# A change to a kernel

A Trainium2 kernel in raw Bass. Each change is traced through the code before it is run; then its result is given, and at the end why.

## The inputs

From the reference program:

~~~python
kernel_name = 'mk_flamingo_gated_d2_seqx_r4_da77c8'
~~~

The reference program's inputs, by name, type and shape:

~~~text
x: float32 [4, 512, 512]
fside_BxS2xS2_0: float32 [4, 512, 512]
ctx_1024: float32 [4, 512, 256]
fside_BxSx2_0: float32 [4, 512, 2]
g_xattn: float32 [2]
g_ffn: float32 [2]
L0_ffn_gate_w: float32 [8, 512]
L0_ffn_gate_b: float32 [8]
L0_ffn_W1: float32 [8, 256, 512]
L0_ffn_W2: float32 [8, 512, 256]
L0_ffn_W3: float32 [8, 256, 512]
L0_ffn_Ws1: float32 [256, 512]
L0_ffn_Ws2: float32 [512, 256]
L0_ffn_Ws3: float32 [256, 512]
L1_xattn_Wq: float32 [512, 512]
L1_xattn_Wkv: float32 [256, 1024]
L1_xattn_Wout: float32 [512, 512]
L1_xattn_bout: float32 [512]
L1_ffn_router_w: float32 [8, 512]
L1_ffn_w1: float32 [8, 512, 128]
L1_ffn_w2: float32 [8, 128, 512]
L1_ffn_w3: float32 [8, 512, 128]
~~~

## The kernel

This version passes the check below. Parts that the changes do not touch are left out, as marked.

~~~python
import math
from contextlib import ExitStack, contextmanager
import numpy as np
import concourse.bass as bass
from concourse import mybir
P = 128
F32 = mybir.dt.float32
BF16 = mybir.dt.bfloat16
F16 = mybir.dt.float16
I32 = mybir.dt.int32
U32 = mybir.dt.uint32
ALU = mybir.AluOpType
# ... lines 13 to 19 left out
HEAD = 16
# ... lines 21 to 30 left out
def signals(nc, prefix):
# ... lines 32 to 36 left out
    with nc.Block() as block:
        @block.gpsimd
        def _(pool):
            pool.dma_reset()
            numbers = sorted(one.num for one in held)
# ... lines 42 to 47 left out
    for one in held:
        nc.release_semaphore(one)
def flamingo_gated_stack(nc, x, fside_sq, ctx, fside_pos, g_xattn, g_ffn, gate_w, gate_b, W1, W2, W3,
                         Ws1, Ws2, Ws3, Wq, Wkv, Wout, bout, router_w, w1, w2, w3, out):
    NB, S, D = x.shape
    TB = S // P
    NT = NB * TB
    DC = D // P
    with ExitStack() as top:
        X = top.enter_context(nc.sbuf_tensor("X", [P, NT, D], F32))
# ... lines 58 to 66 left out
        before = top.enter_context(nc.sbuf_tensor("before", [P, P], BF16))
        ones_b = top.enter_context(nc.sbuf_tensor("ones_b", [P, P], BF16))
        l0_xattn(nc, X, PS, identf, identb, tg, ln_eps, before, ones_b, x, fside_sq, ctx, g_xattn, g_ffn, fside_pos, Wkv, tables, k_raw, v_dram)
# ... lines 70 to 72 left out
        l0_ffn(nc, X, PS, identf, tg, ln_eps, before, ones_b, gate_w, gate_b, W1, W2, W3, Ws1, Ws2, Ws3, k_raw, tables, k_parts,
# ... lines 74 to 76 left out
        l1_ffn(nc, X, PS, identf, identb, tg, ln_eps, before, ones_b, router_w, w1, w2, w3, out)
def l0_xattn(nc, X, PS, identf, identb, tg, ln_eps, before, ones_b, x, fside_sq, ctx, g_xattn, g_ffn, fside_pos, Wkv,
             tables_dram, k_raw, v_dram):
    NB, S, D = x.shape
    TB, DC = S // P, D // P
    I0 = ctx.shape[2]
    IC = I0 // P
    with ExitStack() as s:
        def sb(name, shape, dt=F32):
            return s.enter_context(nc.sbuf_tensor(name, shape, dt))
# ... lines 87 to 126 left out
        xh = sb("xh", [P, TB, D])
# ... lines 128 to 130 left out
        mv = sb("mv", [P, TB, 2])
        sd = sb("sd", [P, TB])
        rstd = sb("rstd", [P, TB])
# ... lines 134 to 138 left out
        up = Linear("_up", D, xh, guw, (0, 4, 0, 1, 2, 6, 4))
# ... lines 140 to 164 left out
        def _(sp):
# ... lines 166 to 172 left out
            with sp.Fori(1, NB) as b:
                sp.wait_ge(up.scales_ready, b)
                sp.dma_start(guw[:], fside_v[bass.ds(b, 1)].rearrange("a p t d -> p (a t) d")).then_inc(up.w_loaded, 16)
                side.sync_load(sp, b)
                sp.wait_ge(down.scales_ready, b)
                sp.dma_start(dw[:], ctx_v[bass.ds(b, 1)].rearrange("a p t d -> p (a t) d")).then_inc(down.w_loaded, 16)
# ... lines 179 to 182 left out
        def _(pool):
# ... lines 184 to 190 left out
            pool.memset(before[:], 1.0).then_inc(counting_ready, 1)
            pool.memset(ones_b[:], 1.0).then_inc(counting_ready, 1)
            pool.wait_ge(counting_ready, 2)
            pool.affine_select(out=before[:], in_=before[:], compare_op=ALU.is_gt, fill=0.0, base=0,
                               pattern=[[1, P]], channel_multiplier=-1).then_inc(counting_ready, 1)
            side.pool(pool)
        def pe_linear(pe, b, L, slots, first):
            pe.wait_ge(L.w_loaded, (b + 1) * 16)
            if L is down:
# ... lines 200 to 207 left out
            if L is up and not first:
# ... lines 209 to 214 left out
            for col, bank in ((L.rs_col, L.brs), (L.s_col, L.bs)):
                for c in range(L.kc):
                    last = nc.tensor.transpose(PS[:, bank, c * P:(c + 1) * P], col[:, c:c + 1].to_broadcast([P, P]), identf[:])
# ... lines 218 to 220 left out
            for c in range(4):
                last = nc.tensor.transpose(PS[:, L.bwsc, c * P:(c + 1) * P],
                                           L.scale[:, 4 + c:5 + c].to_broadcast([P, P]), identf[:])
# ... lines 224 to 267 left out
        def _(act):
# ... lines 269 to 272 left out
            def root(b):
                act.wait_ge(var_ready, b + 1)
                nc.scalar.activation(sd[:], mv[:, :, 1], ACT.Sqrt, bias=ln_eps[:]).then_inc(sd_ready, 1)
# ... lines 276 to 287 left out
        def vector_scales(v, b, L, ch, meanwhile=(None, None)):
# ... lines 289 to 305 left out
            ch.step(nc.vector.tensor_tensor(L.ws[:], L.w[:], PS[:, L.bs, 0:L.k].unsqueeze(1).to_broadcast([P, 4, L.k]), ALU.mult))
# ... lines 307 to 312 left out
            ch.step(nc.vector.tensor_tensor(L.xs[:], L.x[:], PS[:, L.brs, 0:L.k].unsqueeze(1).to_broadcast([P, 4, L.k]), ALU.mult))
# ... lines 314 to 320 left out
            nc.vector.tensor_scalar(L.wq[:], L.ws[:], ROUNDER, None, ALU.subtract).then_inc(L.wq_ready, 1)
# ... lines 322 to 325 left out
            nc.vector.tensor_scalar(L.xq[:], L.xs[:], ROUNDER, None, ALU.subtract).then_inc(L.xq_ready, 1)
# ... lines 327 to 335 left out
        def _(v):
            v.wait_ge(x_loaded[0], 16)
            STATS, SCALES, Y = TB + 1, 16, TB - 1
            def rows(b, t):
                return X[:, bass.ds(b * TB + t, 1), :].rearrange("p a d -> p (a d)")
            def norm_steps(b):
# ... lines 342 to 345 left out
                def normalize():
                    ch.wait()
                    v.nop(nofuse=True)
                    for t in range(TB):
                        last = nc.vector.bn_aggr(mv[:, t, :], stats[:, t, :])
                    last.then_inc(var_ready, 1)
                    v.wait_ge(sd_ready, b + 1)
                    ch.step(nc.vector.reciprocal(rstd[:], sd[:]))
                    ch.wait()
                    for t in range(TB):
                        last = nc.vector.tensor_scalar(xh[:, t, :], rows(b, t), mv[:, t, 0:1], rstd[:, t:t + 1],
                                                       ALU.subtract, ALU.mult)
                    last.then_inc(up.x_ready, 1)
                return stats_of_rows, normalize
            def batch(b, first, last):
                ch = Chain(v, steps, b * (2 * SCALES + Y))
                xb = X[:, bass.ds(b * TB, TB), :]
# ... lines 363 to 368 left out
                for t in range(TB):
                    v.wait_ge(silu_ready, b * TB + t + 1)
                    one = nc.vector.tensor_tensor(a[:, t, :], silu_g[:, t, :], hs[:, t, I0:], ALU.mult)
                one.then_inc(down.x_ready, 1)
                v.wait_ge(down.x_ready, b + 1)
                vector_scales(v, b, down, ch, (None, None) if last else norm_steps(b + 1))
                for t in range(TB):
                    v.wait_ge(down.product_done, b * TB + t + 1)
                    one = nc.vector.scalar_tensor_tensor(y[:, t, :], PS[:, t, :], down.scale[:, t:t + 1], down.wsc_row[:],
                                                         ALU.mult, ALU.mult)
                    if t < TB - 1:
                        ch.step(one)
                one.then_inc(y_ready, 1)
# ... lines 382 to 398 left out
class Weights:
# ... lines 400 to 402 left out
        self.E, self.I, self.D = W1_d.shape
# ... lines 404 to 413 left out
    def sync(self, sp):
        for n, (w1, w3, w2) in enumerate(self.sources):
# ... lines 416 to 422 left out
    def tensor(self, pe, f):
# ... lines 424 to 432 left out
        for m, block in enumerate(blocks):
# ... lines 434 to 441 left out
def moe_front(nc, X, PS, identf, ln_eps, moe, router_w, before, ones_b, gate_b, softmax_first, weights, pos,
              tile_set, token_of, xn_dram, shared=None, load_weights=None):
    NB, TB = moe.NT // 4, 4
    D = X.shape[2]
    DC, E, I, IC = D // P, moe.E, moe.I, moe.IC
    with ExitStack() as s:
        def sb(name, shape, dt=F32):
            return s.enter_context(nc.sbuf_tensor(f"{moe.name}r_{name}", shape, dt))
        sem = s.enter_context(signals(nc, f"{moe.name}_"))
        xh = sb("xh", [P, TB, D])
        xe = xh if moe.dt == F32 else sb("xe", [P, TB, D], moe.dt)
        xT = [sb(f"xT{k}", [P, DC, TB * P]) for k in range(2)]
        stats = sb("stats", [P, TB, 6])
        mv = sb("mv", [P, TB, 2])
        sd = sb("sd", [P, TB])
        rstd = sb("rstd", [P, TB])
# ... lines 458 to 472 left out
        xh_ready = sem("xh_ready")
        xe_ready = sem("xe_ready") if moe.dt != F32 else xh_ready
# ... lines 475 to 483 left out
        router = Router(nc, sb, sem, PS[:, 4, :], moe, before, ones_b, logits, gate_b_row, softmax_first, weights, pos,
                        tile_set, token_of, xh[:].rearrange("p t d -> p (t d)").bitcast(F16))
# ... lines 486 to 525 left out
        def _(sp):
            sp.dma_start(rw[0:E, :], router_w).then_inc(rw_loaded, 16)
            if gate_b is not None:
# ... lines 529 to 537 left out
        def _(v):
            ch = Chain(v, steps)
            def norm(b):
# ... lines 541 to 543 left out
                for t in range(TB):
                    last = nc.vector.bn_aggr(mv[:, t, :], stats[:, t, :])
                last.then_inc(var_ready, 1)
                v.wait_ge(sd_ready, b + 1)
                ch.step(nc.vector.reciprocal(rstd[:], sd[:]))
# ... lines 549 to 553 left out
                for t in range(TB):
                    last = nc.vector.tensor_scalar(xh[:, t, :], X[:, b * TB + t, :],
                                                   mv[:, t, 0:1], rstd[:, t:t + 1], ALU.subtract, ALU.mult)
                last.then_inc(xh_ready, 1)
                if moe.dt != F32:
                    v.wait_ge(xh_ready, b + 1)
                    if b:
                        v.wait_ge(xn_stored, b * 16)
                    nc.vector.tensor_copy(xe[:], xh[:]).then_inc(xe_ready, 1)
            def add(b):
                for j in range(b * TB, (b + 1) * TB):
                    v.wait_ge(z_ready, j + 1)
                    nc.vector.tensor_tensor(X[:, j, :], X[:, j, :], Z[j % TB][:], ALU.add).then_inc(added, 1)
# ... lines 567 to 575 left out
            v.wait_ge(xh_ready, NB)
# ... lines 577 to 580 left out
            if gate_b is not None:
# ... lines 582 to 590 left out
        def _(act):
# ... lines 592 to 597 left out
            def root(b):
                act.wait_ge(var_ready, b + 1)
                nc.scalar.activation(sd[:], mv[:, :, 1], ACT.Sqrt, bias=ln_eps[:]).then_inc(sd_ready, 1)
# ... lines 601 to 658 left out
        def _(pe):
# ... lines 660 to 667 left out
            def turn(b):
                pe.wait_ge(xh_ready, b + 1)
# ... lines 670 to 673 left out
                for c in range(DC):
                    for t in range(TB):
                        last = nc.tensor.transpose(PS[:, c, t * P:(t + 1) * P], xh[:, t, c * P:(c + 1) * P], identf[:])
# ... lines 677 to 715 left out
class Router:
    def __init__(self, nc, sb, sem, bank, moe, before, ones_b, logits, gate_b_row, softmax_first, weights, pos,
                 tile_set, token_of, onehot):
        self.nc, self.bank, self.moe, self.before, self.ones_b, self.logits = nc, bank, moe, before, ones_b, logits
# ... lines 720 to 764 left out
        self.upto, self.front, self.full = (one[:].rearrange("p t e -> p (t e)").rearrange("p (e t) -> p e t", t=NT)
                                            for one in (self.rank, self.score, self.is_top))
# ... lines 767 to 779 left out
        last = [(k, t) for k in range(2) for t in range(self.moe.NT)][-1]
# ... lines 781 to 796 left out
    def tensor(self, pe):
# ... lines 798 to 800 left out
        self.nc.tensor.matmul(self.bank[:, 0:n], self.before[:], m, start=True, stop=True)
        self.nc.tensor.matmul(self.bank[:, n:2 * n], self.ones_b[:], m, start=True, stop=True).then_inc(self.ranks_done, 1)
    def vector(self, v):
# ... lines 804 to 808 left out
        def over_e(col):
            return col.unsqueeze(2).to_broadcast(self.by_tile)
        def over_t(row):
            return row.unsqueeze(1).to_broadcast(self.by_tile)
        def over_tiles(col):
            return col.unsqueeze(2).to_broadcast([P, E, NT])
        v.wait_ge(self.iotas_ready, 6)
        choice = self.logits
        if self.softmax_first:
            do(nc.vector.tensor_reduce(self.top[:, 0, :], self.logits[:], AX.X, ALU.max))
            nc.vector.tensor_tensor(self.rank[:], self.logits[:], over_e(self.top[:, 0, :]), ALU.subtract).then_inc(self.shifted, 1)
# ... lines 820 to 835 left out
        if self.softmax_first:
            do(nc.vector.tensor_tensor(self.prod, self.mask[:], self.score[:].unsqueeze(1).to_broadcast([P, 2, NT, E]), ALU.mult))
            do(nc.vector.tensor_reduce(self.weights[:], self.prod, AX.X, ALU.add))
        else:
            v.wait_ge(self.mask_ready, 1)
            nc.vector.tensor_tensor(self.first[:], self.top[:, 1, :], self.top[:, 0, :], ALU.subtract).then_inc(self.shifted, 1)
# ... lines 842 to 849 left out
        do(nc.vector.tensor_tensor(self.front[:], self.upto[:], self.tile_total[:], ALU.subtract))
        do(nc.vector.tensor_copy(self.start[:], self.front[:, :, 0]))
        do(nc.vector.tensor_tensor(self.count[:], self.upto[:, :, NT - 1], self.start[:], ALU.subtract))
        do(nc.vector.tensor_tensor(self.front[:], self.front[:], over_tiles(self.start[:]), ALU.subtract))
        do(nc.vector.tensor_tensor(self.full[:], over_tiles(self.count[:]), self.thresholds[:].unsqueeze(1).to_broadcast([P, E, NT]), ALU.is_gt))
        do(nc.vector.tensor_reduce(self.tiles_of[:], self.full[:], AX.X, ALU.add))
        do(nc.vector.tensor_tensor_scan(self.tiles_upto[:], self.zero[:, 0, 0:E], self.tiles_of[:], 0.0, ALU.add, ALU.add))
        do(nc.vector.tensor_tensor(self.shift[:], self.tiles_upto[:], self.tiles_of[:], ALU.subtract))
# ... lines 858 to 860 left out
        do(nc.vector.tensor_tensor(self.prod, self.mask[:], self.slot[:].unsqueeze(1).to_broadcast([P, 2, NT, E]), ALU.mult))
# ... lines 862 to 865 left out
        do(nc.vector.tensor_tensor(self.tile_f[:], self.posf[:], self.part_f[:], ALU.subtract))
        do(nc.vector.tensor_scalar(self.tile_f[:], self.tile_f[:], 1.0 / P, None, ALU.mult))
        for k in range(2):
            ch.step(nc.vector.tensor_tensor(self.in_tile[:, k], self.tile_f[:, k].unsqueeze(2).to_broadcast([P, NT, R]),
                                            self.tile_iota[:].unsqueeze(1).to_broadcast([P, NT, R]), ALU.is_equal))
        ch.wait()
        for k in range(2):
            ch.step(nc.vector.tensor_tensor(self.in_tile[:, k], self.in_tile[:, k],
                                            self.token_id[:].unsqueeze(2).to_broadcast([P, NT, R]), ALU.mult))
            ch.step(nc.vector.tensor_tensor(self.at_part[:, k], self.part_f[:, k].unsqueeze(2).to_broadcast([P, NT, P]),
                                            self.column[:].unsqueeze(1).to_broadcast([P, NT, P]), ALU.is_equal))
        ch.wait()
        nc.vector.tensor_copy(self.pos[:], self.posf[:]).then_inc(self.slots_ready, 1)
        do(nc.vector.tensor_tensor(self.past, self.tile_iota[:].unsqueeze(2).to_broadcast([P, R, E - 1]),
                                   self.tiles_upto[:, 0:E - 1].unsqueeze(1).to_broadcast([P, R, E - 1]), ALU.is_ge))
# ... lines 881 to 884 left out
class KeyRotation:
# ... lines 886 to 898 left out
        self.cut = sem("k_cut")
        self.parts_stored = [sem(f"k_parts_stored{k}") for k in range(2)]
        self.steps = sem("k_steps")
    def at(self, group, turn, lag):
        half = turn // 2 - lag
        batch, chunk = group + half // self.DC, half % self.DC
        number = batch * self.DC + chunk
        if isinstance(number, int) and not 0 <= number < self.units:
            return None
        return number, batch, chunk
    def sync_start(self, sp):
        sp.dma_start(self.tab[:], self.tables_dram.rearrange("b p k s -> p b k s")).then_inc(self.tab_loaded, 16)
    def sync(self, sp, group, turn):
        if turn % 2:
            return
        unit = self.at(group, turn, 0)
        if unit:
# ... lines 916 to 918 left out
            sp.dma_start(self.raw[k][:, 0, :], self.k_raw[bass.ds(m, 1)].rearrange("a p s -> p (a s)")).then_inc(self.raw_loaded[k], 16)
        unit = self.at(group, turn, self.LAG + 1)
        if unit:
            m, b, c = unit
            sp.wait_ge(self.cut, m + 1)
            sp.dma_start(self.k_parts[bass.ds(b, 1), :, c * P:(c + 1) * P, :].rearrange("a i p s -> p (a i) s"),
# ... lines 925 to 928 left out
    def vector(self, v, group, turn):
        unit = self.at(group, turn, self.LAG)
# ... lines 931 to 936 left out
        if turn % 2 == 0:
# ... lines 938 to 943 left out
            ch.step(nv.tensor_tensor(raw, raw, self.tab[:, bass.ds(b, 1), 0, :], ALU.mult))
            ch.step(nv.tensor_tensor(swapped, swapped, self.tab[:, bass.ds(b, 1), 1, :], ALU.mult))
            ch.wait()
            ch.step(nv.tensor_tensor(raw, raw, swapped, ALU.add))
        else:
# ... lines 949 to 954 left out
            ch.step(nv.tensor_tensor(raw, raw, parts[:, 0:1, :], ALU.subtract))
# ... lines 956 to 958 left out
            nv.tensor_tensor(parts[:, 2:3, :], raw, parts[:, 1:2, :], ALU.subtract).then_inc(self.cut, 1)
def expert_tiles(nc, PS, ident, moe, W13, W2, tile_set, token_of, xn_dram, y_dram, keys):
    I, IC, T, dt = moe.I, moe.IC, moe.tiles, moe.dt
    D = xn_dram.shape[1]
    DC = D // P
    U = UNROLL
    with ExitStack() as s:
        def sb(name, shape, dt=F32):
            return s.enter_context(nc.sbuf_tensor(f"{moe.name}_{name}", shape, dt))
# ... lines 968 to 991 left out
        def pipelined(eng, stages, beside=None):
            deepest = max(lag for _, lag in stages)
            G = 2 * U
            def turn(group, i, when):
                if beside:
                    beside(group, i)
                for fn, lag in stages:
                    if when(lag):
# ... lines 1000 to 1014 left out
        def _(pool):
            def gather(j, k):
# ... lines 1017 to 1019 left out
                pool.tensor_copy(idx[:, k:k + 1], token_of[:, bass.ds(j, 1)]).then_inc(idx_ready, 1)
                pool.wait_ge(idx_ready, j + 1)
                pool.nop(nofuse=True)
                pool.indirect_dma_start(out=G[k][:], out_offset=None, in_=xn_dram,
                                        in_offset=bass.IndirectOffsetOnAxis(ap=idx[:, k:k + 1].bitcast(U32), axis=0)).then_inc(gathered[k], 16)
            pipelined(pool, [(gather, 0)])
        @block.tensor
        def _(pe):
# ... lines 1028 to 1037 left out
            expert = [bass.RuntimeValue.of_register_unchecked(one).with_bounds(min_val=0, max_val=moe.E - 1) for one in number]
            def read_expert(j, k):
                pe.reg_load(number[k], tile_set[0:1, bass.ds(j, 1)])
            def up(j, k):
# ... lines 1042 to 1045 left out
                for c in range(DC):
                    last = nc.tensor.matmul(PS[:, 2 + k % 2, 0:2 * I], GT[k][:, c, :],
                                            W13[:, bass.ds(e, 1), c, :].rearrange("p a n -> p (a n)"), start=(c == 0), stop=(c == DC - 1))
# ... lines 1049 to 1057 left out
            def down(j, k):
# ... lines 1059 to 1062 left out
                for c in range(IC):
                    last = nc.tensor.matmul(PS[:, 6 + k % 2, :], HT[k][:, c, :],
                                            W2[:, bass.ds(e, 1), c, :].rearrange("p a n -> p (a n)"), start=(c == 0), stop=(c == IC - 1))
                last.then_inc(y_done, 1)
            pipelined(pe, [(turn_x, 0), (up, 1), (turn_h, th), (down, th + 1), (read_expert, 0)])
            for one in number:
                pe.free_register(one)
# ... lines 1070 to 1103 left out
        def _(sp):
            def store(j, k):
                sp.wait_ge(y_ready, j + 1)
                sp.dma_start(y_v[bass.ds(j, 1)].rearrange("a p d -> p (a d)"), Y[k][:]).then_inc(y_stored[k], 16)
# ... lines 1108 to 1112 left out
class Combine:
    def __init__(self, nc, sb, sem, X, dt, weights, pos, tgate, y_dram, ring, homes=()):
        self.nc, self.X, self.weights, self.pos, self.tgate, self.y_dram, self.ring = nc, X, weights, pos, tgate, y_dram, ring
        self.NT, D = X.shape[1], X.shape[2]
# ... lines 1117 to 1123 left out
    def pool(self, pool, t):
# ... lines 1125 to 1127 left out
        for k in range(2):
            pool.indirect_dma_start(out=self.rows[r][k], out_offset=None, in_=self.y_dram,
                                    in_offset=bass.IndirectOffsetOnAxis(ap=self.pos[:, k, t:t + 1].bitcast(U32), axis=0),
# ... lines 1131 to 1141 left out
def combine_and_store(nc, X, moe, weights, pos, tgate, y_dram, out):
    NT = moe.NT
    with ExitStack() as s:
        def sb(name, shape, dt=F32):
            return s.enter_context(nc.sbuf_tensor(f"{moe.name}c_{name}", shape, dt))
# ... lines 1147 to 1168 left out
def l0_ffn(nc, X, PS, identf, tg, ln_eps, before, ones_b, gate_w, gate_b, W1, W2, W3, Ws1, Ws2, Ws3,
           k_raw, tables_dram, k_parts, weights, pos, ys):
    E, I, D = W1.shape
    NT = X.shape[1]
    moe = l0_moe(NT, E, I)
    with ExitStack() as s:
        def sb(name, shape, dt=F32):
            return s.enter_context(nc.sbuf_tensor(f"f0_{name}", shape, dt))
# ... lines 1177 to 1181 left out
        moe_front(nc, X, PS, identf, ln_eps, moe, gate_w, before, ones_b, gate_b, True, weights, pos, tile_set, token_of, xn,
                  shared=(W13, W2T, tg[:, 2:3], (W1, W2, W3, Ws1, Ws2, Ws3)))
        expert_tiles(nc, PS, identf, moe, W13, W2T, tile_set, token_of, xn, ys, (k_raw, tables_dram, k_parts))
class SideJobs:
# ... lines 1186 to 1190 left out
    def __init__(self, nc, sb, sem, PS, identf, ctx, fside_pos, Wkv, tables_dram, k_raw, v_dram):
# ... lines 1192 to 1195 left out
        self.CC, self.TB, self.D = C // P, self.S // P, Wkv.shape[1] // 2
# ... lines 1197 to 1214 left out
        self.one = sb("one", [1, 1])
# ... lines 1216 to 1236 left out
    def sync_load(self, sp, b):
        sp.wait_ge(self.made, self.count(b - 1, "r", 0))
        sp.dma_start(self.cin[:], self.ctx_v[bass.ds(b, 1)].rearrange("a p t c -> p (a t) c")).then_inc(self.ctx_loaded, 16)
        sp.dma_start(self.pos[:], self.fside_pos[bass.ds(b, 1)]).then_inc(self.ctx_loaded, 16)
    def sync_store(self, sp, b):
        for c in range(self.DC):
            sp.wait_ge(self.taken, self.count(b, "k", c))
            sp.dma_start(self.k_raw[bass.ds(b * self.DC + c, 1)].rearrange("a p s -> p (a s)"), self.kf[:, c, :]).then_inc(self.k_stored, 16)
        for t in range(self.TB):
            sp.wait_ge(self.taken, self.count(b, "v", t))
            sp.dma_start(self.v_dram[bass.ds(b, 1), :, :, t, :].rearrange("a c p n -> p (a c) n"),
# ... lines 1248 to 1252 left out
    def tensor_start(self, pe):
        nc = self.nc
        pe.wait_ge(self.rows_ready, self.NPOS + 1 + self.NPOS + 4 + 2 + 2)
        nc.tensor.matmul(self.bank[:, 0:1], self.freq_row[:], self.one[:], start=True, stop=True)
        nc.tensor.matmul(self.bank[:, 1:2], self.sign_row[:], self.one[:], start=True, stop=True).then_inc(self.cols_done, 1)
# ... lines 1258 to 1309 left out
    def pool(self, pool):
# ... lines 1311 to 1313 left out
        fills = [(self.coord[0][:], 0.0), (self.coord[1][:], 0.0), (self.one[:], 1.0)]
# ... lines 1315 to 1326 left out
        def batch(b, first):
# ... lines 1328 to 1336 left out
            for k, quarter in ((0, 0.25), (1, 0.0)):
                rest = self.rest[:, k, :]
                do(g.tensor_scalar(self.turns[:], self.ang[:], 1 / (2 * math.pi), quarter, ALU.mult, ALU.add))
                do(g.tensor_scalar(self.turns[:], self.turns[:], ROUNDER, ROUNDER, ALU.add, ALU.subtract))
# ... lines 1341 to 1355 left out
            pool.dma_start(self.tables_dram[bass.ds(b, 1)].rearrange("a p k s -> p (a k) s"), self.tab[:]).then_inc(self.tab_stored, 16)
# ... lines 1357 to 1360 left out
def rotate_and_cut(eng, ch, src, swapped, turned, tab, n, parts, ready):
    cos = tab[:, 0, :].unsqueeze(1).to_broadcast([P, n, 512])
    sin = tab[:, 1, :].unsqueeze(1).to_broadcast([P, n, 512])
# ... lines 1364 to 1371 left out
    ch.step(eng.tensor_tensor(turned, turned, parts[0], ALU.subtract))
# ... lines 1373 to 1376 left out
    eng.tensor_tensor(parts[2], turned, parts[1], ALU.subtract).then_inc(ready, 1)
def attention(nc, X, PS, identf, identb, ones_b, tg, ln_eps, tgate, Wq, Wout, bout, tables_dram, k_parts, v_dram, routed):
    NT, D = X.shape[1], X.shape[2]
    NB, TB, DC, S = NT // 4, 4, D // P, 512
    HU = P // HEAD
# ... lines 1382 to 1384 left out
    FOUR = 4 * HEAD
    EVEN = [range(i * HEAD, (i + 1) * HEAD) for i in range(SLOTS)]
    ODD = [range(FOUR + i * HEAD, FOUR + (i + 1) * HEAD) for i in range(4)] + [range(i * HEAD, (i + 1) * HEAD) for i in range(2)]
    ROWS = (EVEN, ODD)
# ... lines 1389 to 1393 left out
    m_rows = nc.dram_tensor("a_m_rows", (NU, 3 * HU, S), BF16).ap()
    with ExitStack() as s:
        def sb(name, shape, dt=F32):
            return s.enter_context(nc.sbuf_tensor(f"a_{name}", shape, dt))
# ... lines 1398 to 1400 left out
        tbias = sb("tbias", [P, D])
        tab = [sb(f"tab{k}", [P, 2, S]) for k in range(1)]
        Q6 = [sb(f"Q6_{k}", [P, 2, HU // 2, S], BF16) for k in range(RING)]
        K6 = [sb(f"K6_{k}", [P, 2, HU // 2, S], BF16) for k in range(RING)]
        V = [sb(f"V{k}", [P, TB, HU, 2 * HEAD]) for k in range(RING)]
        E = [sb(f"E{k}", [P, 4, S]) for k in range(2)]
        xh = sb("xh", [P, TB, D])
        xT = sb("xT", [P, DC, S])
        stats = sb("stats", [P, TB, 6])
        mv = sb("mv", [P, TB, 2])
        sd = sb("sd", [P, TB])
        rstd = sb("rstd", [P, TB])
# ... lines 1413 to 1415 left out
        top = sb("top", [P, HU, TB])
        ntop = sb("ntop", [P, TB, HU])
        mcut = sb("mcut", [P, TB, 3, HU], BF16)
        mT = sb("mT", [3 * HU, S], BF16)
# ... lines 1420 to 1434 left out
        var_ready, sd_ready, xh_ready, bias_added = sem("var_ready"), sem("sd_ready"), sem("xh_ready"), sem("bias_added")
# ... lines 1436 to 1451 left out
        o_normed = sem("o_normed")
        a_turned = sem("a_turned")
        aT_ready = sem("aT_ready")
        projected = sem("projected")
        x_added = sem("x_added")
        x_turned = sem("x_turned")
        steps_norm, steps_rotate, steps_max, steps_out = sem("steps_norm"), sem("steps_rotate"), sem("steps_max"), sem("steps_out")
        def is_unit(b, c):
            return 0 <= 4 * b + c < NU
        def is_batch(b):
            return 0 <= b < NB
        def before(b, c, n):
            c -= n
            while c < 0:
                b, c = b - 1, c + DC
            while c >= DC:
                b, c = b + 1, c - DC
            return b, c
        def jobs(b, c, slot):
            found = []
            def add(when, kind, unit, extra=None):
                if when == slot and is_unit(*unit):
                    found.append((kind, unit, extra))
            if b == NB:
                add(3, "o", before(b, c, 1), 1)
                add(5, "a", before(b, c, 1))
                for t in range(TB):
                    for d in range(DC):
# ... lines 1480 to 1496 stand in the diff
                for c in range(DC):
                    turn(b, c)
            turn(NB, 0)
        def is_last_part(kind, extra):
            return {"q": lambda: extra == DC - 1, "p": lambda: extra[1] == DC - 1}.get(kind, lambda: True)()
        def bank_of(kind, unit, extra):
            return PS[:, (7, 4, 5, 0)[extra[0]], :] if kind == "p" and unit[0] == NB - 1 else PS[:, 7, :]
        def n_unit(unit, per=1):
            b, c = unit
# ... lines 1506 to 1513 stand in the diff
        def n_st(unit, step, h):
            b, c = unit
            return b * (DC * 32) + c * 32 + step * 4 + h + 1
        block = s.enter_context(nc.Block())
        def batch_to_norm(b, c):
            nb = {0: b + 1 if b == -1 else None, DC - 1: b + 2}.get(c)
            return nb if nb is not None and is_batch(nb) else None
        def tiles_to_add(b, c):
            if b == -1:
                return [TB + 2 * c, TB + 2 * c + 1]
            if b == 0:
                return [3 * TB + c]
            return []
        def is_first(unit, n=1):
            return 4 * unit[0] + unit[1] - n < 0
        @block.sync
        def _(sp):
            sp.dma_start(wq[:], Wq.rearrange("(c p) n -> p c n", p=P)).then_inc(w_loaded, 16)
            sp.dma_start(wo[:], Wout.rearrange("(c p) n -> p c n", p=P)).then_inc(w_loaded, 16)
            sp.dma_start(tbias[:], bout.partition_broadcast(P)).then_inc(w_loaded, 16)
            def turn(b, c):
                unit = before(b, c, -3)
                if not is_unit(*unit):
                    return
                k = unit[1]
                if unit[1] == 0:
                    if not is_first(unit):
                        sp.wait_ge(parts_ready, n_unit(unit) - 1)
                    sp.dma_start(tab[0][:], tables_dram[bass.ds(unit[0], 1)].rearrange("a p k s -> p (a k) s")).then_inc(tab_loaded, 16)
                if not is_first(unit, RING):
                    sp.wait_ge(pv_done, n_unit(unit, 8) - RING * 8)
                for i, part in enumerate(K_PART):
                    by_head = k_parts[bass.ds(unit[0], 1), part, k * P:(k + 1) * P, :].rearrange("a (h o d) s -> o d (a h) s", o=2, d=HEAD)
                    for o in range(2):
                        at = ROWS[o][i]
                        sp.dma_start(K6[k][at.start:at.stop, o], by_head[o]).then_inc(kv_loaded[k], 16)
                sp.dma_start(V[k][:].rearrange("p t h d -> p (t h d)"), v_dram[bass.ds(unit[0], 1), k].rearrange("a p t n -> p (a t n)")).then_inc(kv_loaded[k], 16)
                sp.wait_ge(parts_ready, n_unit(unit))
                u_q = q_parts[bass.ds(unit[0] * DC + k, 1)]
                sp.dma_start(u_q.rearrange("a i p s -> p (a i) s"), parts[:]).then_inc(q_stored, 16)
                sp.wait_ge(q_stored, n_unit(unit, 16))
                for i, part in enumerate(Q_PART):
                    by_head = q_parts[bass.ds(unit[0] * DC + k, 1), part].rearrange("a (h o d) s -> o d (a h) s", o=2, d=HEAD)
                    for o in range(2):
                        at = ROWS[o][i]
                        sp.dma_start(Q6[k][at.start:at.stop, o], by_head[o]).then_inc(q_loaded[k], 16)
            turns(sp, turn)
        @block.gpsimd
        def _(pool):
# ... lines 1563 to 1565 left out
            def turn(b, c):
                for t in tiles_to_add(b, c):
                    rows.pool(pool, t)
                q = before(b, c, -3)
# ... lines 1570 to 1576 left out
                unit = before(b, c, -1)
# ... lines 1578 to 1580 left out
                row = m_rows[bass.ds(unit[0] * DC + unit[1], 1)]
# ... lines 1582 to 1594 left out
        def _(pe):
            pe.wait_ge(w_loaded, 48)
            B = PS[:, 7, :]
            def do(kind, unit, extra):
                b, c = unit
                if kind == "x":
                    pe.wait_ge(xh_ready, b + 1)
                    for t in range(TB):
                        last = nc.tensor.transpose(B[:, t * P:(t + 1) * P], xh[:, t, extra * P:(extra + 1) * P], identf[:])
# ... lines 1604 to 1609 left out
                if kind == "m":
                    pe.wait_ge(mcut_ready, n_unit(unit))
                    for t in range(TB):
                        last = nc.tensor.transpose(PS[0:3 * HU, 7, t * 64:(t + 1) * 64].bitcast(BF16),
# ... lines 1614 to 1636 left out
            def turn(b, c):
                def slot(n):
                    for job in jobs(b, c, n):
                        kind, unit, extra = job
                        goes_on = {"q": lambda: extra > 0, "p": lambda: extra[1] > 0 or (unit[0] == NB - 1 and extra[0] > 0)}.get(kind, lambda: False)()
                        if prior[0] is not None and not goes_on:
# ... lines 1643 to 1659 left out
                def maxima(unit, h, pair):
# ... lines 1661 to 1671 left out
                    for o in range(2):
                        at = slice(o * FOUR, (o + 1) * FOUR)
                        last = nc.tensor.matmul(PS[:, 2 * pair + o, :], Q6[k][at, o, h // 2, t * P:(t + 1) * P], K6[k][at, o, h // 2, :],
# ... lines 1675 to 1688 left out
                for step in range(8):
# ... lines 1690 to 1692 left out
                    if step == 0:
                        values(before(b, c, 1), 7)
# ... lines 1695 to 1703 left out
        def _(act):
            for k in range(RING):
                nc.scalar.copy(K6[k][MAX_AT[0]:MAX_AT[0] + 3, 0].rearrange("p h s -> p (h s)"),
                               ones_b[MAX_AT[0]:MAX_AT[0] + 3, 0:1].to_broadcast([3, HU // 2 * S])).then_inc(ones_ready, 1)
                for buf in (Q6[k], K6[k]):
                    nc.scalar.activation(buf[MAX_AT[1]:FOUR, 1].rearrange("p h s -> p (h s)"),
                                         ones_b[MAX_AT[1]:FOUR, 0:1].to_broadcast([FOUR - MAX_AT[1], HU // 2 * S]), ACT.Copy, scale=0.0).then_inc(ones_ready, 1)
                act.wait_ge(ones_ready, 4 * k + 3)
                nc.scalar.copy(K6[k][MAX_AT[1]:MAX_AT[1] + 3, 1].rearrange("p h s -> p (h s)"),
                               ones_b[MAX_AT[1]:MAX_AT[1] + 3, 0:1].to_broadcast([3, HU // 2 * S])).then_inc(ones_ready, 1)
            def turn(b, c):
                def slot(n):
                    for kind, unit, extra in jobs(b, c, n):
# ... lines 1717 to 1724 left out
                                act.wait_ge(parts_ready, n_unit(unit) - 1)
                            nc.scalar.activation(qf[:, 0, :], PS[:, 7, :], ACT.Copy, scale=HEAD ** -0.5).then_inc(qf_ready, 1)
                        if kind == "m":
                            act.wait_ge(m_turned, n_unit(unit))
                            if not is_first(unit):
                                act.wait_ge(m_stored, n_unit(unit, 16) - 16)
                            nc.scalar.copy(mT[:], PS[0:3 * HU, 7, 0:S // 2].bitcast(BF16)).then_inc(mT_ready, 1)
                        if kind == "a":
                            act.wait_ge(a_turned, n_unit(unit))
                            if unit == (1, 0):
                                act.wait_ge(rows.tile_added, NT)
                            if unit[1] == 0 and unit[0] >= 2:
                                act.wait_ge(projected, (unit[0] - 1) * TB)
                            nc.scalar.copy(attnT[unit[0] % 2][:, unit[1], :], PS[:, 7, :]).then_inc(aT_ready, 1)
                def exps(unit, step, hs):
                    if not is_unit(*unit):
                        return
                    for h in hs:
                        act.wait_ge(st_done, n_st(unit, step, h))
                        if h == 0 and not (is_first(unit) and step < 2):
                            act.wait_ge(pv_done, n_unit(unit, 8) - 8 + step - 1)
                        nc.scalar.activation(E[step % 2][:, h, :], PS[:, 4 + h % 2, :], ACT.Exp).then_inc(exp_done, 1)
                def take_sum(unit, g):
                    if not is_unit(*unit):
                        return
                    act.wait_ge(pv_done, n_unit(unit, 8) - 4 + 4 * g)
                    if not (is_first(unit) and g == 0):
                        act.wait_ge(o_turned, n_unit(unit, 2) - 2 + g)
                    nc.scalar.copy(OT[:], PS[:, 6, :]).then_inc(OT_ready, 1)
                for step in range(8):
                    nb = batch_to_norm(b, c)
                    if step == 3 and nb is not None:
                        act.wait_ge(var_ready, nb + 1)
# ... lines 1758 to 1768 stand in the diff
        def _(v):
            v.wait_ge(w_loaded, 48)
            nc.vector.tensor_scalar(tbias[:], tbias[:], tgate, None, ALU.mult).then_inc(tbias_ready, 1)
            v.wait_ge(tbias_ready, 1)
            rows.vector_start(v)
            for t in range(TB):
                rows.vector(v, t)
            NORM, MAXCUT = TB + 1, 4
            def turn(b, c):
                tasks = {n: [] for n in range(16)}
                def at(n, fn):
                    tasks[n].append(fn)
                for i, t in enumerate(tiles_to_add(b, c)):
                    at(10 + 4 * i, lambda t=t: rows.vector(v, t))
                nb = batch_to_norm(b, c)
                if nb is not None:
                    chn = Chain(v, steps_norm, nb * NORM)
                    for t in range(TB):
                        def stat(t=t):
                            v.wait_ge(rows.tile_added, nb * TB + t + 1)
                            if t == 0 and nb:
                                v.wait_ge(sd_ready, nb)
                            chn.step(nc.vector.bn_stats(stats[:, t, :], X[:, bass.ds(nb * TB + t, 1), :].rearrange("p a d -> p (a d)")))
                        at(t, stat)
                    def aggregate():
                        chn.wait()
                        v.nop(nofuse=True)
                        for t in range(TB):
                            last = nc.vector.bn_aggr(mv[:, t, :], stats[:, t, :])
                        last.then_inc(var_ready, 1)
                    def normalize():
                        v.wait_ge(sd_ready, nb + 1)
                        chn.step(nc.vector.reciprocal(rstd[:], sd[:]))
# ... lines 1802 to 1826 stand in the diff
                    def cut_max():
                        v.wait_ge(maxed, n_max(m, HU - 1, 1))
                        if not is_first(m):
                            v.wait_ge(m_turned, n_unit(m) - 1)
                        chm.step(nc.vector.tensor_scalar(ntop[:], top[:].rearrange("p h t -> p t h"), -1.0, None, ALU.mult))
                        chm.wait()
                        chm.step(nc.vector.tensor_copy(mcut[:, :, 0, :], ntop[:]))
                        chm.wait()
                        chm.step(nc.vector.tensor_tensor(ntop[:], ntop[:], mcut[:, :, 0, :], ALU.subtract))
                        chm.wait()
                        chm.step(nc.vector.tensor_copy(mcut[:, :, 1, :], ntop[:]))
# ... lines 1838 to 1844 stand in the diff
                            v.wait_ge(o_turned, n_unit(unit, 2) - 1 + extra)
                            o = PS[:, 7, :].rearrange("p (t h d) -> p t h d", t=TB, h=4)
                            cho = Chain(v, steps_out, n_unit(unit, 2) - 2 + extra)
                            cho.step(nc.vector.reciprocal(rsum[:], o[:, :, :, HEAD:HEAD + 1]))
                            cho.wait()
                            if not is_first(unit, 2):
                                v.wait_ge(a_turned, n_unit(unit) - 2)
                            lo = extra * 4 * HEAD
                            nc.vector.tensor_tensor(attn[unit[1] % 2][:, :, lo:lo + 4 * HEAD].rearrange("p t (h d) -> p t h d", d=HEAD),
                                                    o[:, :, :, 0:HEAD], rsum[:].to_broadcast([P, TB, 4, HEAD]), ALU.mult).then_inc(o_normed, 1)
                            v.wait_ge(o_normed, n_unit(unit, 2) - 1 + extra)
                        if kind == "p" and is_last_part(kind, extra):
                            n_tile = unit[0] * TB + extra[0]
                            v.wait_ge(projected, n_tile + 1)
                            nc.vector.scalar_tensor_tensor(X[:, n_tile, :], bank_of(kind, unit, extra), tgate, X[:, n_tile, :],
                                                           ALU.mult, ALU.add).then_inc(x_added, 1)
                heads = max_heads(b, c)
# ... lines 1862 to 1874 stand in the diff
    E, D, I = w1.shape
    NT, DC = X.shape[1], D // P
    TB, NB = 4, NT // 4
    HE = E // 2
    WI = HE * I
    assert WI == 512 and DC == 4 and E * DC == 32
    tgate = tg[:, 3:4]
    with ExitStack() as s:
        def sb(name, shape, dt=F32):
            return s.enter_context(nc.sbuf_tensor(f"f1_{name}", shape, dt))
        sem = s.enter_context(signals(nc, "f1_"))
        W13 = sb("W13", [P, DC, 2, E, I], BF16)
        W2T = sb("W2", [P, E, D], BF16)
        rw = sb("rw", [E, D])
        rwT = sb("rwT", [P, DC, 32])
        pick = sb("pick", [P, E])
        earlier = sb("earlier", [P, E, E])
        xh = [sb(f"xh{k}", [P, TB, D]) for k in range(2)]
        xT = sb("xT", [P, DC, TB * P])
        xb = [sb(f"xb{k}", [P, DC, TB * P], BF16) for k in range(2)]
        lT = sb("lT", [P, TB * P])
        stats = sb("stats", [P, TB, 6])
        mv = sb("mv", [P, TB, 2])
        sd = sb("sd", [P, TB])
        rstd = sb("rstd", [P, TB])
        logits = sb("logits", [P, TB, E])
        top = sb("top", [P, TB])
        shifted = sb("shifted", [P, TB, E])
# ... lines 1903 to 1915 left out
        steps_norm, var_ready, sd_ready, xh_ready = sem("steps_norm"), sem("var_ready"), sem("sd_ready"), sem("xh_ready")
# ... lines 1917 to 1939 left out
        def _(pool):
# ... lines 1941 to 1945 left out
            for h in range(2):
                for e in range(h * HE, (h + 1) * HE):
                    for m, w in enumerate((w1, w3)):
# ... lines 1949 to 1956 left out
            def weigh(j, h):
# ... lines 1958 to 1962 left out
                gate = gates[(j // TB) % 2][:, j % TB, h * HE:(h + 1) * HE].unsqueeze(2).to_broadcast([P, HE, I])
# ... lines 1964 to 1973 left out
        def _(v):
# ... lines 1975 to 1982 left out
            def statistics(b):
# ... lines 1984 to 1987 left out
                for t in range(TB):
                    last = nc.vector.bn_aggr(mv[:, t, :], stats[:, t, :])
                last.then_inc(var_ready, 1)
            def normalize(b):
# ... lines 1992 to 1994 left out
                chn.step(nc.vector.reciprocal(rstd[:], sd[:]))
# ... lines 1996 to 1998 left out
                for t in range(TB):
                    last = nc.vector.tensor_scalar(xh[b % 2][:, t, :], X[:, b * TB + t, :], mv[:, t, 0:1], rstd[:, t:t + 1],
                                                   ALU.subtract, ALU.mult)
                last.then_inc(xh_ready, 1)
                v.wait_ge(xh_ready, b + 1)
            GATE = 8
            def choose(b):
# ... lines 2006 to 2014 left out
                nc.vector.tensor_tensor(shifted[:], logits[:], top[:].unsqueeze(2).to_broadcast([P, TB, E]), ALU.subtract).then_inc(shifted_ready, 1)
                mine = logits[:].unsqueeze(3).to_broadcast(by_pair)
                other = logits[:].unsqueeze(2).to_broadcast(by_pair)
                nc.vector.tensor_tensor(above[:], other, mine, ALU.is_gt)
                do(nc.vector.tensor_tensor(level[:], other, mine, ALU.is_equal))
                do(nc.vector.tensor_tensor(level[:], level[:], earlier[:].unsqueeze(1).to_broadcast(by_pair), ALU.mult))
# ... lines 2021 to 2028 left out
                nc.vector.tensor_tensor(gates[b % 2][:], ex[:], den[:].unsqueeze(2).to_broadcast([P, TB, E]), ALU.mult).then_inc(gates_ready, 1)
# ... lines 2030 to 2037 left out
            def add(j):
                v.wait_ge(y_done, j + 1)
                nc.vector.scalar_tensor_tensor(X[:, j, :], PS[:, 5 + j % 2, :], tgate, X[:, j, :], ALU.mult, ALU.add).then_inc(x_added, 1)
            statistics(0)
            normalize(0)
            statistics(1)
            normalize(1)
            choose(0)
            for j in range(NT):
# ... lines 2047 to 2050 left out
                if b + 2 < NB and t == 1:
                    normalize(b + 2)
# ... lines 2053 to 2059 left out
        def _(act):
# ... lines 2061 to 2063 left out
            def root(b):
                act.wait_ge(var_ready, b + 1)
                nc.scalar.activation(sd[:], mv[:, :, 1], ACT.Sqrt, bias=ln_eps[:]).then_inc(sd_ready, 1)
# ... lines 2067 to 2094 left out
            for one in first_jobs:
                job(*one)
            expo(0)
            for j in range(NT):
# ... lines 2099 to 2104 left out
                for one in side_jobs(b, t, 0):
                    job(*one)
# ... lines 2107 to 2109 left out
                for one in side_jobs(b, t, 1):
                    job(*one)
            take_h(NT - 1)
        @block.tensor
        def _(pe):
# ... lines 2115 to 2118 left out
            def job(kind, b, c):
                if kind == "x":
                    if c == 0:
                        pe.wait_ge(xh_ready, b + 1)
# ... lines 2123 to 2126 left out
                    for t in range(TB):
                        last = nc.tensor.transpose(SIDE[:, t * P:(t + 1) * P], xh[b % 2][:, t, c * P:(c + 1) * P], identf[:])
# ... lines 2129 to 2173 left out
            for one in first_jobs:
                job(*one)
            for j in range(NT):
                b, t = j // TB, j % TB
                up(j, 0)
                for one in side_jobs(b, t, 0):
                    job(*one)
# ... lines 2181 to 2183 left out
                for one in side_jobs(b, t, 1):
                    job(*one)
# ... lines 2186 to 2208 left out
~~~

## The check

Each version is built for the chip and then run in the instruction-level simulator with its race detector on. The run must end, and the outputs must be finite and agree with the reference within bounds. A version can fail by a data race, a semaphore race, a deadlock, NaN or inf, wrong values, a read of memory that it has not written, or a refusal by the build. The simulator fills memory that was never written with NaN and refuses most reads of bytes that still belong to an earlier tile.

## Change 1, to the kernel above

~~~diff
--- before.py
+++ after.py
@@ -1480,17 +1480,20 @@
                         add(8 + 2 * t + d // 2, "p", (b - 1, 0), (t, d))
                 return found
             crowded = c == 0
-            for d, when in enumerate((0, 0, 1, 2) if crowded else (0, 1, 2, 3)):
+            for d, when in enumerate((0, 0, 1, 1) if crowded else (0, 1, 2, 3)):
                 add(when, "q", before(b, c, -3), d)
-            add(3 if crowded else 4, "o", before(b, c, 1), 1)
-            add(5 if crowded else 6, "a", before(b, c, 1))
-            add(9, "m", before(b, c, -1))
             if crowded:
-                for d, when in enumerate((6, 7, 8, 10)):
-                    add(when, "x", (b + 1, 0), d)
-            add(11 if crowded else 10, "o", (b, c), 0)
-            for d, when in enumerate((13, 14, 15, 15) if crowded else (12, 13, 14, 15)):
+                add(2, "x", (b + 1, 0), 0)
+                add(3, "x", (b + 1, 0), 1)
+            add(4, "o", before(b, c, 1), 1)
+            add(6, "a", before(b, c, 1))
+            add(7, "m", before(b, c, -1))
+            if crowded:
+                add(8, "x", (b + 1, 0), 2)
+                add(9, "x", (b + 1, 0), 3)
+            for d, when in enumerate((10, 11, 12, 12) if crowded else (9, 10, 11, 12)):
                 add(when, "p", (b - 1, 0), (c, d))
+            add(14, "o", (b, c), 0)
             return found
         def turns(eng, turn):
             for b in range(-1, NB):
@@ -1506,8 +1509,9 @@
             return b * (DC * per) + (c + 1) * per
         def n_ring(unit, per):
             return (unit[0] + 1) * per
+        AHEAD = 2
         def max_heads(b, c):
-            return [(before(b, c, -1), 4 + st) if st < 4 else (before(b, c, -2), st - 4) for st in range(8)]
+            return [(before(b, c, -1), HU - AHEAD + st) if st < AHEAD else (before(b, c, -2), st - AHEAD) for st in range(8)]
         def n_max(unit, h, pair):
             b, c = unit
             return b * (DC * HU * 2) + c * HU * 2 + h * 2 + pair + 1
@@ -1758,11 +1762,11 @@
                         nc.scalar.activation(sd[:], mv[:, :, 1], ACT.Sqrt, bias=ln_eps[:]).then_inc(sd_ready, 1)
                     exps((b, c), step, (0, 1))
                     slot(2 * step)
-                    exps((b, c), step, (2, 3))
                     if step == 0:
                         take_sum(before(b, c, 1), 1)
                     if step == 4:
                         take_sum((b, c), 0)
+                    exps((b, c), step, (2, 3))
                     slot(2 * step + 1)
             turns(act, turn)
         @block.vector
@@ -1802,25 +1806,29 @@
                         chn.wait()
                         if nb:
                             v.wait_ge(xT_ready, nb * DC)
-                        for t in range(TB):
-                            last = nc.vector.tensor_scalar(xh[:, t, :], X[:, bass.ds(nb * TB + t, 1), :].rearrange("p a d -> p (a d)"),
-                                                           mv[:, t, 0:1], rstd[:, t:t + 1], ALU.subtract, ALU.mult)
-                        last.then_inc(xh_ready, 1)
-                    def add_bias():
-                        v.wait_ge(xh_ready, nb + 1)
-                        nc.vector.tensor_tensor(X[:, bass.ds(nb * TB, TB), :], X[:, bass.ds(nb * TB, TB), :],
-                                                tbias[:].unsqueeze(1).to_broadcast([P, TB, D]), ALU.add).then_inc(bias_added, 1)
-                        v.wait_ge(bias_added, nb + 1)
+                    def normalize_tile(t):
+                        one = nc.vector.tensor_scalar(xh[:, t, :], X[:, nb * TB + t, :], mv[:, t, 0:1], rstd[:, t:t + 1],
+                                                      ALU.subtract, ALU.mult)
+                        if t == TB - 1:
+                            one.then_inc(xh_ready, 1)
+                    def add_bias(t):
+                        if t == 0:
+                            v.wait_ge(xh_ready, nb + 1)
+                        nc.vector.tensor_tensor(X[:, nb * TB + t, :], X[:, nb * TB + t, :], tbias[:], ALU.add).then_inc(bias_added, 1)
+                        if t == TB - 1:
+                            v.wait_ge(bias_added, (nb + 1) * TB)
                     at(4, aggregate)
-                    at(8, normalize)
-                    at(12, add_bias)
+                    at(7, normalize)
+                    for t in range(TB):
+                        at(8 + t, lambda t=t: normalize_tile(t))
+                        at(12 + t, lambda t=t: add_bias(t))
                 q = before(b, c, -3)
                 if is_unit(*q):
                     def swap():
                         v.wait_ge(qf_ready, n_unit(q))
                         v.nop(nofuse=True)
                         nc.vector.stream_shuffle(swapped[:], qf[:], PAIR_SWAP).then_inc(swapped_ready, 1)
-                    at(5, swap)
+                    at(6, swap)
                 m = before(b, c, -1)
                 if is_unit(*m):
                     chm = Chain(v, steps_max, (n_unit(m) - 1) * MAXCUT)
@@ -1838,7 +1846,7 @@
                         chm.wait()
                         nc.vector.tensor_tensor(mcut[:, :, 2, :], ntop[:], mcut[:, :, 1, :], ALU.subtract).then_inc(mcut_ready, 1)
                         v.wait_ge(mcut_ready, n_unit(m))
-                    at(7, cut_max)
+                    at(2 * AHEAD - 1, cut_max)
                 def outs(n):
                     for kind, unit, extra in jobs(b, c, n):
                         if kind == "o":
@@ -1862,13 +1870,16 @@
                 for n in range(16):
                     unit, h = heads[n // 2]
                     pair = n % 2
+                    if n % 2 == 0:
+                        outs(n)
                     if is_unit(*unit):
                         v.wait_ge(scored, n_max(unit, h, pair))
                         t = 2 * (h % 2) + pair
                         nc.vector.tensor_reduce(top[:, h - h % 2:h - h % 2 + 2, t], PS[:, 2 * pair:2 * pair + 2, :], AX.X, ALU.max).then_inc(maxed, 1)
                     for fn in tasks[n]:
                         fn()
-                    outs(n)
+                    if n % 2:
+                        outs(n)
             turns(v, turn)
             v.wait_ge(x_added, NT)
 def l1_ffn(nc, X, PS, identf, identb, tg, ln_eps, before, ones_b, router_w, w1, w2, w3, out):
~~~

### Trace

1. The hunks in diff order.
 - `jobs`: moves the bank-7 jobs. Crowded turns (c == 0) become q 0,0,1,1; x 2,3; o(prev) 4; a 6; m 7; x 8,9; p 10,11,12,12; o 14. Other turns become q 0-3; o 4; a 6; m 7; p 9-12; o 14. The `b == NB` branch is unchanged.
 - `max_heads`: the split goes from 4 to `AHEAD = 2`, which moves the heads over banks 0-3 and `top` two steps earlier.
 - ACT loop: `take_sum` (bank 6, `OT`, `pv_done`, `o_turned`) moves in front of `exps(..., (2, 3))`.
 - DVE norm: `normalize` moves to 7, `normalize_tile(t)` is at 8+t, and `add_bias(t)` is at 12+t. `bias_added` now counts TB per batch. `swap` moves to 6.
 - `cut_max` goes from 7 to `2 * AHEAD - 1` = 3.
 - DVE loop: `outs(n)` runs before the reduce for even n and after the tasks for odd n.

2. Job order in bank 7. The accumulation groups of q and p must not be cut by another job. In a crowded turn q occupies 0,0,1,1 and x starts at 2. p occupies 10,11,12,12, with the last x at 9 and o at 14. In other turns q is 0-3 with o at 4, and p is 9-12 with o at 14. No group is split.

 p for batch b-1 needs `a` of (b-1, 3). That job is at slot 6 of turn (b, 0), before p at 10.

3. Does x of batch b+1 overwrite `xT` while q of (b, 3) still reads it in turn (b, 0)? The last q part is now at slot 1, where ACT runs `nc.scalar.activation(qf[:, 0, :], PS[:, 7, :], ...)` on the finished product. x begins at slot 2, so the q matmuls are complete by then. The suspicion closes on that order, provided ACT is the engine that drains x; step 5 settles who does.

4. When does `xh` exist for each x job? For b >= 0, turn (b, 0) turns batch b+1. `batch_to_norm(b - 1, 3)` gives (b - 1) + 2 = b+1, so `xh` was normalized one turn earlier. With b = 0, turn (-1, 3) gives nb = 1 and x(1) follows in turn (0, 0) at slot 2. These turns are sound.

 The first trip differs. In turn (-1, 0), `batch_to_norm` takes `{0: b + 1 if b == -1 else None, ...}.get(0)` = 0, so nb = 0 is normalized in this very turn. `crowded` is true as well, so `add(2, "x", (b + 1, 0), 0)` is tested with unit (0, 0). `is_unit(0, 0)` is 0 <= 0 < NU, so the job exists at slot 2, and the second at slot 3. The old slots were 6, 7, 8 and 10.

5. Which engine empties bank 7 after an x transpose? The DVE `outs` handles "o" and "p" only, as its printed branches show. GpSimd has no access to PSUM, and neither does DMA (the Trainium skill's PSUM page), and TensorE cannot read PSUM. That leaves ACT, whose `slot(n)` walks every job and reads bank 7 for q, m and a. The ACT branch for x is among the omitted lines 1717-1724. Its place in the loop is nevertheless fixed by `for kind, unit, extra in jobs(b, c, n)`: it runs in slot 2, and it must wait for the transpose it copies.

6. Turn (-1, 0) by hand.
 - Units: q is before(-1, 0, -3) = (-1, 3), index -1, so no unit. m is (-1, 1), index -3, so none. The o, a and p units are negative too. The only jobs are x parts 0-3 at slots 2, 3, 8, 9.
 - DVE: the stat tasks run at n = 0-3, and `aggregate` at n = 4 gives `var_ready` = 1. No head is a unit, so there is no `scored` wait. At n = 7 `normalize` executes `v.wait_ge(sd_ready, nb + 1)`, that is `sd_ready` >= 1.
 - `xh_ready` reaches 1 only in `normalize_tile(3)` at n = 11, behind that wait in the same queue.
 - PE: steps 0 and 1 have no real scores or values. Slot 2 executes `pe.wait_ge(xh_ready, b + 1)` with b = 0, so `xh_ready` >= 1.
 - ACT: step 0 has nothing (`exps`, `take_sum` and the slots are empty). In step 1, `exps((-1, 0), 1, ...)` returns, then `slot(2)` takes x part 0 and waits for the PE transpose. The square root is guarded by `if step == 3 and nb is not None:` and comes two steps later in the same queue.

7. The ring closes. ACT in slot 2 waits for the PE transpose. PE waits for `xh_ready` >= 1. DVE can give that only after `sd_ready` >= 1. ACT gives `sd_ready` only at step 3, behind slot 2. Could some other place supply the first `sd_ready`? The printed increment is the ACT activation at step 3, once per nb. In the old order x part 0 was at slot 6, which is step 3, after `nc.scalar.activation(sd[:], ...)` at the head of that step; that order had no ring. Each engine queue holds its waits in program order, so no timing avoids the cycle.

8. Heads and `cut_max`. HU is 128 / 16 = 8. Slots n = 0-3 reduce heads 6 and 7 of unit T+1, and n = 4-15 reduce heads 0-5 of T+2. `cut_max` at n = 3 runs after the reduce of head 7, pair 1, in that iteration. It waits `maxed` >= n_max(m, 7, 1) and copies `top` into `ntop` with `chm.wait()` before n = 4 rewrites `top`. An even AHEAD keeps the pair slices `h - h % 2` whole. The PE side of this order is in omitted lines; `max_heads` is common to both if PE calls it.

9. `take_sum`. At step 4 it needs `pv_done` after values 0-3, which depend on the exps of step 3, already done. At step 0 it needs `values(before(b, c, 1), 7)`, which depends on the previous turn's exps. Neither depends on heads 2 and 3 of the current step, unless an omitted PE line places values after such a need.

10. Bias and norm tiles. `add_bias(0)` waits `xh_ready` before X is rewritten, and the tile reads of X precede it. The last one waits `bias_added` >= (nb + 1) * TB, which matches four increments per batch. `normalize_tile` follows the `chn.wait()` on `rstd`. The x reads of the previous `xh` are covered by `v.wait_ge(xT_ready, nb * DC)`. These hold.

11. Weighing. The head order, the bias count and the bank-7 grouping show no fault in the printed lines. The fault of steps 6 and 7 lies in the first attention turn and holds on every schedule: ACT, PE and DVE stop for ever before batch 0 is normalized. Its one inferred link is that ACT drains x, and the other engines are excluded by the printed DVE branches and the PSUM access rules. The forecast is a deadlock.

Verdict before the run: it deadlocks (chance of passing: 3 in 100).

### Result

The version deadlocked.

~~~text
DeadlockException: Deadlock detected!
simulate(): machine quiescent with 32 timeline(s) still parked — deadlock:
  core 0 I-10434: parked on SemWait { wait: SyncWait { sync_type: semaphore, id: 120, ant_name: Some("a_x_turned"), wait_mode: sem_ge_imm, wait_value: Some(1), wait_reg: None }, receive_overhead_ns: 8 }
  core 0 I-11897: parked on SemWait { wait: SyncWait { sync_type: semaphore, id: 249, ant_name: Some("a_sd_ready"), wait_mode: sem_ge_imm, wait_value: Some(1), wait_reg: None }, receive_overhead_ns: 7 }
[cut]
~~~

## Trying a fix

Steps 6 and 7 found it: the ACT wait on `a_x_turned` for 1 and the DVE wait on `a_sd_ready` for 1 are that ring; the message is then cut. Turn (-1, 0) alone needs x slots 6 and 7, behind the step 3 square root; slots 8 and 9 already are.

~~~diff
--- before.py
+++ after.py
@@ -1484,6 +1484,6 @@
                 add(when, "q", before(b, c, -3), d)
             if crowded:
-                add(2, "x", (b + 1, 0), 0)
-                add(3, "x", (b + 1, 0), 1)
+                add(6 if b == -1 else 2, "x", (b + 1, 0), 0)
+                add(7 if b == -1 else 3, "x", (b + 1, 0), 1)
             add(4, "o", before(b, c, 1), 1)
             add(6, "a", before(b, c, 1))
~~~

In the first turn ACT now issues the square root before it waits for any x transpose, and DVE reaches `xh_ready` without needing PE. The a and m jobs of slots 6 and 7 have no unit there, so bank 7 stays free and the order of parts is kept. Later turns keep slots 2 and 3. The remaining risk is a second fault that the early deadlock hid, likely in the left-out PE order around heads, values and bank 7. Chance of passing: 85 in 100.

The patched version passed the check.

The pass confirms that the ring is gone in the simulator and that the check finds no second fault behind it; the patched version was not run on a chip. It cures the fault and adds no wait. It gives up the early slots only for two x parts of the first turn, and every later turn keeps 2 and 3. ACT could instead take the first square root before `slot(2)`. The forecast's doubt about PE's order rested on left-out lines.

## Why change 1 failed

The rule comes from the code: each engine passes its waits in program order, so a result must be produced ahead of the producer's own first wait that depends on it. The old x slots 6, 7, 8, 10 protected these lines, as the first came at step 3, after the square root at that step's head. The Trainium skill's page on hangs names an unsatisfiable set of semaphore waits as a cause, so a chip would hang too (not run).

The trace in hindsight. The forecast was right. Steps 6 and 7 decided it, and the pass after only the first turn's x slots moved supports them. Step 5 inferred ACT as the engine that empties bank 7, because its x branch is left out; the parked wait on `a_x_turned` agrees with this, though the message names no engine. Step 8 on PE's order of heads and step 9 on the place of `values` also rest on left-out lines. The failing run settles neither, as it stopped earlier; the patched version keeps both changes and passes, which supports them in the simulator.

To carry over. When jobs move to earlier slots in a hand-scheduled pipeline, walk the first turn, where a batch is normalized and used in the same turn, and check that each engine's producing step comes before its own first wait that depends on the result.
